# A change to a kernel

A Trainium2 kernel in raw Bass. Each change is traced through the code before it is run; then its result is given, and at the end why.

## The inputs

From the reference program:

~~~python
kernel_name = 'mk_macaron_d1_jaxref_r8_3e8491'
~~~

The reference program's inputs, by name, type and shape:

~~~text
L0_attn_x: float32 [8, 256, 256]
L0_attn_wq_idx: float32 [256, 2048]
L0_attn_wk_idx: float32 [256, 128]
L0_attn_w_iw: float32 [256, 16]
L0_attn_wq: float32 [256, 2048]
L0_attn_wk: float32 [256, 128]
L0_attn_wv: float32 [256, 128]
L0_attn_wo: float32 [2048, 256]
L0_ffn_gate_w: float32 [256, 8]
L0_ffn_w_gate: float32 [8, 256, 176]
L0_ffn_w_up: float32 [8, 256, 176]
L0_ffn_w_down: float32 [8, 176, 256]
L0_ffn_sw_gate: float32 [256, 352]
L0_ffn_sw_up: float32 [256, 352]
L0_ffn_sw_down: float32 [352, 256]
~~~

## The kernel

This version passes the check below. Parts that the changes do not touch are left out, as marked.

~~~python
import numpy as np
import concourse.bass as bass
import concourse.mybir as mybir
from contextlib import ExitStack
T = 2048
D = 256
NG = 4
GT = 512
NH = 16
# ... lines 10 to 15 stand in the diff
SCALE = float(128) ** -0.5
EPS = 1e-5
def segments(c):
    out, at = [], 128 * c
    while at < 128 * (c + 1):
        e = at // HE
        end = min(128 * (c + 1), HE * (e + 1))
# ... lines 23 to 32 stand in the diff
    ctx = ExitStack()
    with ctx:
# ... lines 35 to 63 stand in the diff
            prog[eng].append((fn, list(waits), None, 0))
        def pe(sem, waits, mms):
            for n, (o, l, r, start, stop) in enumerate(mms):
                def fn(e, o=o, l=l, r=r, start=start, stop=stop):
                    return e.matmul(o, l, r, start=start, stop=stop, skip_group_check=True)
                w = waits if n == 0 else ()
                if n == len(mms) - 1:
                    return op("pe", fn, w, sem)
                quiet("pe", fn, w)
        def three(o, pairs, first=True, last=True):
            seq = [q for lh, ll, rh, rl in pairs for q in ((lh, rh), (lh, rl), (ll, rh))]
            return [(o, a, b, first and i == 0, last and i == len(seq) - 1) for i, (a, b) in enumerate(seq)]
        def f(ap):
            return ap.bitcast(f32)
        def copy(eng, o, i, waits, sem=None):
            if eng == "act":
                return op("act", lambda e: e.activation(o, i, ACT.Copy), waits, sem)
            return op(eng, lambda e: e.tensor_copy(o, i), waits, sem)
        def tt(eng, o, a, b, alu, waits, sem=None):
            return op(eng, lambda e: e.tensor_tensor(o, a, b, alu), waits, sem)
        def load(dst, src, waits, sem):
# ... lines 85 to 91 stand in the diff
        def weight(src, n, dst, waits=(), eh="act", el="dve"):
            s = nst[0] % 2
            nst[0] += 1
            t = load(stage[:, s, 0:n], src, stage_free[s], f"w{s}")
            hi, lo = dst[:, 0:n], dst[:, n:2 * n]
            a = copy(eh, hi, stage[:, s, 0:n], [t, *waits], "split_" + eh)
            b = tt(el, lo, stage[:, s, 0:n], f(hi), ALU.subtract, [a], "split_" + el)
            stage_free[s] = [b]
            return b
        def norm(g, ready, xn, xn_free, eng="dve"):
            for i in range(4):
                t = op("dve", lambda e, i=i: e.bn_stats(st[:, i, :], X[:, 4 * g + i, :]), ready if i == 0 else [])
            for i in range(4):
                t = op("dve", lambda e, i=i: e.bn_aggr(mv[:, i, :], st[:, i, :]), [t] if i == 0 else [])
            a, b, y, v = nt[:, :, 0], nt[:, :, 1], nt[:, :, 3], mv[:, :, 1]
            t = op("dve", lambda e: e.tensor_scalar(a, v, EPS, None, ALU.add), [t])
            t = op("dve", lambda e: e.tensor_scalar(b.bitcast(i32), a.bitcast(i32), 1, None,
                                                    ALU.logical_shift_right), [t])
            t = op("dve", lambda e: e.tensor_scalar(y.bitcast(i32), b.bitcast(i32), -1.0, float(0x5f3759df),
                                                    ALU.mult, ALU.add), [t])
            for _ in range(3):
                t = tt(eng, b, y, y, ALU.mult, [t])
                t = tt(eng, b, b, a, ALU.mult, [t])
                t = op(eng, lambda e: e.tensor_scalar(b, b, -0.5, 1.5, ALU.mult, ALU.add), [t])
                t = tt(eng, y, y, b, ALU.mult, [t])
            for i in range(4):
                t = op(eng, lambda e, i=i: e.tensor_scalar(xn[:, i, :], X[:, 4 * g + i, :], mv[:, i, 0:1],
                                                           nt[:, i, 3:4], ALU.subtract, ALU.mult),
# ... lines 120 to 131 stand in the diff
                    else:
# ... lines 133 to 143 stand in the diff
            GH = sb(f"GH{n}", [128, 3, GT], f32r, fs)
            GL = sb(f"GL{n}", [128, 3, GT], f32r, fs)
            CB = sb(f"CB{n}", [128, 4, GT], f32, fs)
            LG = sb(f"LG{n}", [128, 4, NE], f32, fs)
            EX = sb(f"EX{n}", [128, 4, NE], f32, fs)
            G1 = sb(f"G1{n}", [128, 4, NE * NE], f32, fs)
# ... lines 150 to 157 left out
            GB, UB, YB, RB = (0, 1), (2, 3), (4, 5), (6, 7)
            s_free, tm_free, cb_free = [[], []], [[], []], [[] for _ in range(4)]
            gh_free = [[], [], []]
            ncb = [0]
            XR = {}
            comb = {}
# ... lines 164 to 175 stand in the diff
                mms = [(PS[6][:, NE * i:NE * i + NE], xf[:, dc, 128 * i:128 * i + 128], gw[:, dc, :], dc == 0, dc == 1)
                       for i in range(4) for dc in range(2)]
                tg = pe("pe_gate", [ta, t_gw] + free[6], mms)
                XR[g] = (ta, th, tl, tp, [tg, tl])
                lg = PS[6][:, 0:32].rearrange("p (t e) -> p t e", e=NE)
# ... lines 181 to 201 left out
                t = op("dve", lambda e: e.reciprocal(sm[:], sm[:]), [t])
                t = tt("dve", EX[:], EX[:], bc(sm), ALU.mult, [t])
                t = op("dve", lambda e: e.scalar_tensor_tensor(EX[:], RK[:], 2.0, EX[:], ALU.is_lt, ALU.mult), [t])
                lg_free[0] = [t]
# ... lines 206 to 212 stand in the diff
                ct_free[0] = [comb[g]]
            def combine_rows(g, c):
                k = ncb[0] % 4
                ncb[0] += 1
                for i, (p, rows, e) in enumerate(segments(c)):
                    src = scratch[NG * n + g].rearrange("(t e) q -> e t q", e=NE)[e:e + 1, :, :]
# ... lines 219 to 226 stand in the diff
                fetch(i)
            prep_route(0)
            tasks = [(g, i) for g in range(NG) for i in range(NC)]
            cbs = {}
            routed = [(g, i) for g, i in tasks if ORDER[i] < 11]
            down_q = {}
            def down(g, i, tok, k3):
                c = ORDER[i]
                w = slots[c]
                for a in range(4):
                    y = PS[YB[a // 2]][:, 256 * (a % 2):256 * (a % 2) + 256]
                    sl = slice(128 * a, 128 * a + 128)
                    mms = [(y, GH[:, k3, sl], w[:, 512:768]), (y, GH[:, k3, sl], w[:, 1280:1536]),
                           (y, GL[:, k3, sl], w[:, 512:768])]
                    mms = [(*m, i == 0 and a % 2 == 0 and q == 0, i == NC - 1 and q == 2) for q, m in enumerate(mms)]
                    wts = [*tok] if a == 0 else []
                    if i == 0:
                        wts = wts + free[YB[a // 2]]
                    t = pe("pe_down", wts, mms)
                gh_free[k3] = [t]
                if i == NC - 1:
                    for b in range(2):
                        xs = X[:, 4 * g + 2 * b:4 * g + 2 * b + 2, :]
                        y = PS[YB[b]][:, :].rearrange("p (t d) -> p t d", d=D)
                        tx = op("dve", lambda e, xs=xs, y=y: e.scalar_tensor_tensor(xs, y, 0.5, xs, ALU.mult, ALU.add),
                                [t], "xres")
                        free[YB[b]] = [tx]
# ... lines 254 to 260 stand in the diff
                    if g == 0 and i + ahead < NC:
                        fetch(i + ahead)
                    if i == 0 and g > 0:
                        for r in range(4):
# ... lines 265 to 299 left out
                if g is not None and g + 1 < NG:
# ... lines 301 to 304 left out
                    elif i == 6:
                        prep_route(g + 1)
                    elif i == 10:
                        prep_comb(g + 1)
# ... lines 309 to 314 stand in the diff
        def fetch1(n):
            c = ORDER[n]
            wt1[c] = weight(wf_in[c], 768, slots1[c])
            if n in (2, 5, 8):
# ... lines 319 to 329 left out
        xres = [None] * NG
        xn = xf[:, :, :].rearrange("p c (t d) -> p (c t) d", d=D)
        XR, normed = {}, {}
        def into_attention(i, free, xn_free):
            if i == 3:
                normed[0] = norm(0, [xres[0]], xn, xn_free)
# ... lines 336 to 342 stand in the diff
        fs = ExitStack()
        A = lambda name, shape, dt=f32: sb(name, shape, dt, fs)
        PTH = R1[:, 16384:17152].rearrange("p (h n) -> p h n", h=2)
        PTL = R1[:, 17152:17920].rearrange("p (h n) -> p h n", h=2)
        OH, OL = R1[:, 17920:18432], R1[:, 18432:18944]
# ... lines 348 to 354 left out
        VH, VL = A("VH", [128, 4, 128], f32r), A("VL", [128, 4, 128], f32r)
# ... lines 356 to 365 left out
        R = A("R", [128, 2, 384])
        I = A("I", [128, 768])
        IW = A("IW", [128, 4, NH])
        QIF = A("QIF", [128, 2, 128])
        QB, SB_, TB, OB, YB = 0, (1, 2), (3, 4), 5, (6, 7)
        free = {k: list(v) for k, v in free1.items()}
        t_wq = [weight(wq_in[k], 512, R1[:, 1024 * k:1024 * k + 1024], edge, "pool", "pool") for k in range(8)]
        t_wo = [weight(wo_in[k], 512, R1[:, 8192 + 1024 * k:8192 + 1024 * k + 1024], edge, "pool", "pool") for k in range(8)]
        xn_free = [[]]
# ... lines 375 to 468 left out
        def head(g, h, wsrc, wtok, F, H, L, wf_, sem, bank=QB):
# ... lines 470 to 476 left out
            t = pe(sem, [th, tl, wtok[k]] + free[bank], three(PS[bank][:, :], pairs))
            p2 = PS[bank][:, :].rearrange("p (b z n) -> p b z n", b=2, z=2)
            t1 = copy("act", F, p2[:, :, 0, :], [t] + rf[wf_], sem + "f")
            t2 = copy("act", H, p2[:, :, 1, :], rf[wf_], sem + "h")
            t3 = tt("dve", L, p2[:, :, 1, :], f(H), ALU.subtract, [t2] + rf[wf_], sem + "l")
            free[bank] = [t3]
            if h == NH - 1 and sem == "pe_q":
                xbuf_free[b] = [t]
            return [t1, t2, t3]
        def products(bank, b, F, H, L, KXF, KXH, KXL, waits, sem):
# ... lines 487 to 490 left out
            return pe(sem, waits + free[bank], mms)
# ... lines 492 to 524 left out
        SMT, PTT, OT, YT = {}, {}, {}, {}
# ... lines 526 to 561 left out
        def normalise(U):
# ... lines 563 to 573 left out
            SMT[U] = list(ts.values())
        def flip_p(U):
            k = U % 2
            for i in range(2):
# ... lines 578 to 584 stand in the diff
                    else:
                        quiet("pe", fn, w)
                th = copy("act", PTH[:, i, :], o[:, 0:384], [t] + rf["pt"], "pth")
                tl = tt("dve", PTL[:, i, :], o[:, 0:384], f(PTH[:, i, :]), ALU.subtract, [th] + rf["pt"], "ptl")
# ... lines 589 to 610 left out
        def wo(U):
# ... lines 612 to 630 left out
            rf["o"] = [t]
            if j == 7:
                xs = X[:, 4 * g + 2 * b:4 * g + 2 * b + 2, :]
                y = PS[bank][:, :].rearrange("p (t d) -> p t d", d=D)
# ... lines 635 to 646 stand in the diff
        idx_project(0, 0)
        for h in range(NH):
            if h + 1 < NH:
                idx_project(0, h + 1)
# ... lines 651 to 676 left out
        for U in range(64):
# ... lines 678 to 741 left out
            if u == 13:
                if g + 1 < NG:
                    pend = topk(g + 1)
                if g + 2 < NG:
                    flip_group(g + 2)
# ... lines 747 to 760 stand in the diff
            if U < 66:
                pv(U - 2)
            if U < 65:
                flip_p(U - 1)
        fs.close()
# ... lines 766 to 775 stand in the diff
        def run(e, name):
            seen = {}
            for fn, waits, sem, inc in prog[name]:
                for s, v in waits:
# ... lines 780 to 783 left out
                if sem is not None:
                    ins.then_inc(sems[sem], inc)
# ... lines 786 to 802 left out
def kernel(**inputs):
# ... lines 804 to 810 left out
    def chunked(w, s):
        w = _np.concatenate([w.transpose(1, 0, 2).reshape(D, NE * HE), s, _np.zeros((D, 32), w.dtype)], axis=1)
        return halves(w).reshape(128, 2, NC, 128).transpose(2, 0, 1, 3).reshape(NC, 128, 256)
    down = _np.concatenate([a["ffn_w_down"].reshape(NE * HE, D), a["ffn_sw_down"],
                            _np.zeros((32, D), a["ffn_w_down"].dtype)], axis=0).reshape(NC, 128, D)
    wf = _np.concatenate([chunked(a["ffn_w_gate"], a["ffn_sw_gate"]), chunked(a["ffn_w_up"], a["ffn_sw_up"]), down],
# ... lines 817 to 829 stand in the diff
        "wq_in": by_pairs(a["attn_wq"]),
        "wo_in": a["attn_wo"].reshape(8, 2, 128, D).transpose(0, 2, 1, 3).reshape(8, 128, 512),
    }
    nc = _bacc.Bacc("TRN2", target_bir_lowering=False, num_devices=1)
    args = []
    for name in arrays:
        arrays[name] = _np.ascontiguousarray(arrays[name])
        args.append(nc.dram_tensor(name, arrays[name].shape, _mybir.dt.from_np(arrays[name].dtype),
                                   kind="ExternalInput").ap())
    args.append(nc.dram_tensor("out_0", (T, D), _mybir.dt.float32, kind="ExternalOutput").ap())
# ... lines 840 to 842 left out
~~~

## The check

Each version is built for the chip and then run in the instruction-level simulator with its race detector on. The run must end, and the outputs must be finite and agree with the reference within bounds. A version can fail by a data race, a semaphore race, a deadlock, NaN or inf, wrong values, a read of memory that it has not written, or a refusal by the build. The simulator fills memory that was never written with NaN and refuses most reads of bytes that still belong to an earlier tile.

## Change 1, to the kernel above

~~~diff
--- before.py
+++ after.py
@@ -10,6 +10,9 @@
 NE = 8
 HE = 176
 NC = 14
+NT = 23
+BLOCK = 2432
+PLACES = [21504 + 4608, 21504 + 7040, 0, 2432, 4864, 8192, 10624, 13056]
 ORDER = [11, 12, 13, 0, 1, 2, 3, 4, 5, 6, 7, 8, 9, 10]
 NEG = -1e30
 MARK = -3e38
@@ -23,10 +26,11 @@
         out.append((at - 128 * c, end - at, e))
         at = end
     return out
-def macaron_kernel(nc, x, ident_in, less_in, gw_in, wf_in, wqi_in, ws_in, wiw_in, wq_in, wo_in, out):
+def macaron_kernel(nc, x, cst_in, row_in, tok_in, less_in, gw_in, wf_in, wex_in, wqi_in, ws_in, wiw_in, wq_in, wo_in, out):
     f32 = mybir.dt.float32
     f32r = mybir.dt.float32r
     i32 = mybir.dt.int32
+    u32 = mybir.dt.uint32
     ALU = mybir.AluOpType
     ACT = mybir.ActivationFunctionType
     AX = mybir.AxisListType
@@ -35,29 +39,49 @@
         def sb(name, shape, dt=f32, stack=ctx):
             return stack.enter_context(nc.sbuf_tensor(name, shape, dt))
         X = sb("X", [128, 16, D])
-        R1 = sb("R1", [128, 21504], f32r)
-        R2 = sb("R2", [128, 9728], f32r)
+        RR = sb("RR", [128, 31232], f32r)
+        R1, R2 = RR[:, 0:21504], RR[:, 21504:31232]
         stage = sb("stage", [128, 2, 768])
         xf = sb("xf", [128, 2, GT])
         xh = sb("xh", [128, 2, 2, GT], f32r)
         xl = sb("xl", [128, 2, 2, GT], f32r)
-        ident = sb("ident", [128, 128])
+        cst = sb("cst", [128, 256])
+        ident, upper = cst[:, 0:128], cst[:, 128:256]
+        ones = sb("ones", [128, 128])
+        IDX = sb("IDX", [128, 2, 2, 8], u32)
+        OFF = sb("OFF", [1, 2, 24], i32)
+        IDT = sb("IDT", [128, 2, NT], u32)
+        TID = sb("TID", [128, 16])
+        zero = sb("zero", [NT, 128])
         gw = sb("gw", [128, 2, NE])
         wiw = sb("wiw", [128, 2, NH])
         st = sb("st", [128, 4, 6])
         mv = sb("mv", [128, 4, 2])
         nt = sb("nt", [128, 4, 4])
         PS = [ctx.enter_context(nc.psum_tensor(f"ps{i}", [128, 512], f32)) for i in range(8)]
+        def dram(name, shape, dt=f32):
+            return nc.dram_tensor(name, shape, dt, kind="Internal").ap()
+        xnd = dram("xnd", [T, D])
+        tabs = [dram(f"tab{h}", [128 * NT, 1]) for h in range(2)]
+        ysd = [dram(f"ysd{h}", [128 * NT, D]) for h in range(2)]
         scratch = nc.dram_tensor("comb_scratch", [2 * NG, 32, 128], f32, kind="Internal").ap()
         prog = {e: [] for e in ("pe", "act", "dve", "pool", "sp")}
         count = {}
         last_of = {}
-        def op(eng, fn, waits=(), sem=None):
-            inc = 16 if eng == "sp" else 1
+        def carve(arena, at, shape):
+            v = arena[:, at:at + int(np.prod(shape))]
+            if len(shape) == 2:
+                v = v.rearrange("p (a b) -> p a b", b=shape[1])
+            elif len(shape) == 3:
+                v = v.rearrange("p (a b c) -> p a b c", b=shape[1], c=shape[2])
+            return v
+        def op(eng, fn, waits=(), sem=None, dma=False):
+            inc = 16 if eng == "sp" or dma else 1
             if sem is None:
                 sem = eng
             count[sem] = count.get(sem, 0) + inc
-            last_of[eng] = (sem, count[sem])
+            if not dma:
+                last_of[eng] = (sem, count[sem])
             prog[eng].append((fn, list(waits), sem, inc))
             return (sem, count[sem])
         def quiet(eng, fn, waits=()):
@@ -85,7 +109,7 @@
             return op("sp", lambda e: e.dma_start(dst, src), waits, sem)
         XT = [None] * NG
         XT[0] = load(X[:, 0:4, :], x[0:512, :].rearrange("(t p) d -> p t d", p=128), [], "x0")
-        t_id = load(ident[:], ident_in, [], "c0")
+        t_id = load(cst[:], cst_in, [], "c0")
         t_gw = load(gw[:], gw_in.rearrange("p (c e) -> p c e", c=2), [], "c1")
         stage_free = [[], []]
         nst = [0]
@@ -120,12 +144,12 @@
                        [t] + xn_free if i == 0 else [], "xn_" + eng)
             return t
         xbuf_free = [[], []]
-        def flip(g, xn, t_xn, banks, bank_free):
+        def flip(g, xn, t_xn, banks, bank_free, xf_free=()):
             pts = []
             for dc in range(2):
                 for i in range(4):
                     o, s = PS[banks[dc]][:, 128 * i:128 * i + 128], xn[:, i, 128 * dc:128 * dc + 128]
-                    fn = lambda e, o=o, s=s: e.transpose(o, s, ident[:])
+                    fn = lambda e, o=o, s=s: e.transpose(o, s, ident)
                     w = ([t_xn, t_id] if dc == 0 else []) + bank_free[dc] if i == 0 else []
                     if i == 3:
                         pts.append(op("pe", fn, w, "pe_xt"))
@@ -133,11 +157,11 @@
                         quiet("pe", fn, w)
             b = g % 2
             for dc in range(2):
-                ta = copy("act", xf[:, dc, :], PS[banks[dc]][:, :], [pts[1]], "xf")
+                ta = copy("act", xf[:, dc, :], PS[banks[dc]][:, :], [pts[1], *xf_free], "xf")
             th = copy("dve", xh[:, b, :, :], xf[:, :, :], [ta] + xbuf_free[b], "xh")
             tl = tt("dve", xl[:, b, :, :], xf[:, :, :], f(xh[:, b, :, :]), ALU.subtract, [th], "xl")
             return ta, th, tl, pts[1]
-        def ffn(n, res_ready, slots, wt, on_group, tail_loads, fetch, ahead, bank_free, ready0=None, hook=None):
+        def ffn(n, res_ready, slots, wt, on_group, tail_loads, fetch, ahead, bank_free, hook=None):
             xn = xf[:, :, :].rearrange("p c (t d) -> p (c t) d", d=D)
             S = sb(f"S{n}", [128, 2, GT], f32, fs)
             TM = sb(f"TM{n}", [128, 2, GT], f32, fs)
@@ -164,12 +188,9 @@
             lg_free, ct_free = [[]], [[]]
             nt_, rt = {}, {}
             def prep_norm(g):
-                nt_[g] = norm(g, res_ready(g), xn, XR[g - 1][4] if g else [], "pool" if n else "dve")
+                nt_[g] = norm(g, res_ready(g), xn, XR[g - 1][4] if g else [], "dve")
             def prep_flip(g):
-                if g == 0 and ready0:
-                    XR[g] = ready0
-                else:
-                    XR[g] = flip(g, xn, nt_[g], RB, [free[6], free[7]])
+                XR[g] = flip(g, xn, nt_[g], RB, [free[6], free[7]])
                 free[6] = free[7] = free[7] + [XR[g][0]]
             def prep_route(g):
                 ta, th, tl, tp = XR[g]
@@ -206,7 +227,7 @@
                 rt[g] = t
             def prep_comb(g):
                 t = pe("pe_gate", [rt[g], t_id] + free[7],
-                       [(PS[7][0:32, 0:128], EX[:, :, :].rearrange("p t e -> p (t e)"), ident[:], True, True)])
+                       [(PS[7][0:32, 0:128], EX[:, :, :].rearrange("p t e -> p (t e)"), ident, True, True)])
                 t = copy("act", CT[:], PS[7][0:32, 0:128], [t] + ct_free[0])
                 free[7] = [t]
                 comb[g] = load(scratch[NG * n + g], CT[:], [t], f"cs{g % 2}")
@@ -219,8 +240,7 @@
                     t = load(CB[p:p + rows, k, :].rearrange("p (t q) -> p t q", q=128),
                              src.to_broadcast([rows, 4, 128]), [comb[g]] + cb_free[k], f"cb{k}")
                 return k, t
-            if not ready0:
-                prep_norm(0)
+            prep_norm(0)
             fetch(0)
             prep_flip(0)
             for i in range(1, ahead):
@@ -254,7 +274,7 @@
                     on_group(g, tx)
                 return t
             last = None
-            for s, (g, i) in enumerate(tasks + [None, None]) if False else enumerate(tasks + [(None, None)] * 2):
+            for s, (g, i) in enumerate(tasks + [(None, None)] * 2):
                 if g is not None:
                     c = ORDER[i]
                     w = slots[c]
@@ -309,6 +329,345 @@
                 if g == NG - 1 and hook:
                     hook(i, free, XR[g][4])
             return free, [last]
+        def gather(dst, src, idx, waits, sem):
+            return op("pool", lambda e: e.indirect_dma_start(
+                out=dst, out_offset=None, in_=src, in_offset=bass.IndirectOffsetOnAxis(ap=idx, axis=0)),
+                waits, sem, dma=True)
+        t_ones = op("pool", lambda e: e.memset(ones[:], 1.0), [])
+        t_zero = op("pool", lambda e: e.memset(zero[:], 0.0), [])
+        t_tid = load(TID[:], tok_in, [], "c4")
+        zeroed = [load(tabs[h].rearrange("(a p) o -> a (p o)", p=128), zero[:], [t_zero], f"z{h}") for h in range(2)]
+        class Moe:
+            def __init__(self, FA, RA, base, ready, on_group, bank_free, edge, eng):
+                self.ready, self.on_group, self.eng = ready, on_group, eng
+                self.free = {k: list(bank_free.get(k, [])) for k in range(8)}
+                self.edge = edge
+                F = lambda at, *shape: carve(FA, at, shape)
+                self.SM_ = F(0, 2, GT)
+                self.TM = F(1024, 2, GT)
+                self.XS = F(0, 4, D)
+                self.S = F(1024, 2, 176)
+                self.G = F(1376, 2, 176)
+                self.YS = F(2048, 2, D)
+                self.GA = F(2560, 2, 2, D)
+                self.XN = F(base, 4, D)
+                b = base + 1024
+                v = {}
+                for name, shape in (("LG", (8, NE)), ("EX", (8, NE)), ("SEL", (8, NE)), ("C", (8, NE)), ("MS", (8, NE)),
+                                    ("CS", (9, NE)), ("RK", (8, NE)), ("NTI", (NE,)), ("NTF", (NE,)), ("BE", (NE,)),
+                                    ("IB", (NE,)), ("mx", (8,)), ("sm", (8,)), ("SH", (8,)), ("SS", (8,)),
+                                    ("G1", (4, 64)), ("G2", (4, 64)), ("ROW", (248,)), ("W2", (32,)),
+                                    ("SL", (2, 128))):
+                    v[name] = F(b, *shape)
+                    b += int(np.prod(shape))
+                assert b <= FA.shape[1], b
+                self.LG, self.EX, self.SEL, self.C, self.MS = v["LG"], v["EX"], v["SEL"], v["C"], v["MS"]
+                self.CS, self.RK, self.NTI, self.NTF, self.BE = v["CS"], v["RK"], v["NTI"], v["NTF"], v["BE"]
+                self.IB, self.mx, self.sm, self.SH, self.SS = v["IB"], v["mx"], v["sm"], v["SH"], v["SS"]
+                self.G1, self.G2, self.ROW, self.W2, self.SL = v["G1"], v["G2"], v["ROW"], v["W2"], v["SL"]
+                self.GH = carve(RA, 0, (3, GT))
+                self.GL = carve(RA, 1536, (3, GT))
+                self.XTH = carve(RA, 0, (3, D))
+                self.XTL = carve(RA, 768, (3, D))
+                self.GTH = carve(RA, 1536, (2, D))
+                self.GTL = carve(RA, 2048, (2, D))
+                self.t_row = load(self.ROW, row_in, edge, "row")
+                self.XR, self.nt = {}, {}
+                self.xn_free, self.xf_free = list(edge), []
+                self.lg = {}
+                self.stored = []
+                self.sm_free = [list(edge), list(edge)]
+                self.tm_free = [list(edge), list(edge)]
+                self.gh_free = [list(edge) for _ in range(3)]
+                self.xs_free = [list(edge) for _ in range(4)]
+                self.xt_free = [list(edge) for _ in range(3)]
+                self.s_free = [list(edge), list(edge)]
+                self.gt_free = [list(edge), list(edge)]
+                self.ys_free = [list(edge), list(edge)]
+                self.ga_free = [list(edge), list(edge)]
+                self.off, self.idt, self.idx, self.w2, self.tab = {}, {}, {}, {}, {}
+                self.ysd = {}
+                self.left = {g: 5 for g in range(NG)}
+                self.experts = []
+            def norm(self, g):
+                self.nt[g] = norm(g, self.ready(g) + self.edge, self.XN, self.xn_free, self.eng)
+                t = load(xnd[512 * g:512 * g + 512, :].rearrange("(t p) d -> p t d", p=128), self.XN,
+                         [self.nt[g]], f"xnd{g % 2}")
+                self.stored.append(t)
+                self.xn_free = [t]
+            def flip(self, g):
+                free = self.free
+                self.XR[g] = flip(g, self.XN, self.nt[g], (6, 7), [free[6], free[7]], self.xf_free)
+                free[6] = free[7] = [self.XR[g][0]]
+                self.xn_free = self.xn_free + [self.XR[g][3]]
+            def logits(self, g):
+                free, o = self.free, 4 * (g % 2)
+                ta, th, tl, tp = self.XR[g]
+                mms = [(PS[6][:, NE * i:NE * i + NE], xf[:, dc, 128 * i:128 * i + 128], gw[:, dc, :], dc == 0, dc == 1)
+                       for i in range(4) for dc in range(2)]
+                tg = pe("pe_gate", [ta, t_gw] + free[6], mms)
+                self.xf_free = [tg, tl]
+                LG, G1, G2 = self.LG[:, o:o + 4, :], self.G1, self.G2
+                t = copy("dve", LG, PS[6][:, 0:32].rearrange("p (t e) -> p t e", e=NE), [tg] + self.lg.get("free", []))
+                free[6] = [t]
+                four = [128, 4, NE, NE]
+                j_ = LG.rearrange("p t (o e) -> p t o e", o=1).to_broadcast(four)
+                e_ = LG.rearrange("p t (e o) -> p t e o", o=1).to_broadcast(four)
+                v = lambda a: a.rearrange("p t (e j) -> p t e j", j=NE)
+                t1 = tt("dve", v(G1), j_, e_, ALU.is_gt, [t])
+                t2 = tt("dve", v(G2), j_, e_, ALU.is_ge, [])
+                less = self.ROW[:, 184:248]
+                lb = less.rearrange("p (o n) -> p o n", o=1).to_broadcast([128, 4, 64])
+                t2 = tt("dve", G2, G2, lb, ALU.mult, [t2, self.t_row])
+                t2 = tt("dve", G1, G1, G2, ALU.max, [t2])
+                RK = self.RK[:, o:o + 4, :]
+                t2 = op("dve", lambda e: e.tensor_reduce(RK, v(G1), AX.X, ALU.add), [t2])
+                self.lg[g] = t2
+            def choose(self, h):
+                LG, EX, SEL, C, RK, mx, sm, CS = (self.LG, self.EX, self.SEL, self.C, self.RK, self.mx, self.sm, self.CS)
+                bc = lambda a: a.rearrange("p (t o) -> p t o", o=1).to_broadcast([128, 8, NE])
+                t = op("dve", lambda e: e.tensor_scalar(SEL, RK, 2.0, None, ALU.is_lt), [self.lg[2 * h + 1]])
+                tc = op("dve", lambda e: e.memset(CS[:, 0, :], 0.0), [])
+                ts = op("dve", lambda e: e.tensor_reduce(mx, LG, AX.X, ALU.max), [])
+                ts = tt("dve", EX, LG, bc(mx), ALU.subtract, [ts])
+                te = op("act", lambda e: e.activation(EX, EX, ACT.Exp), [ts])
+                for i in range(8):
+                    tc = tt("dve", CS[:, i + 1, :], CS[:, i, :], SEL[:, i, :], ALU.add, [tc, t])
+                tp = pe("pe_gate", [tc, t_id, t_ones] + self.free[6],
+                        [(PS[6][:, 0:72], ones[:], CS.rearrange("p t e -> p (t e)"), True, False),
+                         (PS[6][:, 0:64], upper, SEL.rearrange("p t e -> p (t e)"), False, True)])
+                t = op("dve", lambda e: e.tensor_reduce(sm, EX, AX.X, ALU.add), [te])
+                t = op("dve", lambda e: e.reciprocal(sm, sm), [t])
+                t = tt("dve", EX, EX, bc(sm), ALU.mult, [t])
+                t = op("dve", lambda e: e.scalar_tensor_tensor(C, EX, 0.5, SEL, ALU.mult, ALU.mult), [t])
+                self.placed = (tp, t)
+            def place(self, h):
+                SEL, C, MS, LG, NTI, NTF, BE, IB, SH, SS, ROW = (
+                    self.SEL, self.C, self.MS, self.LG, self.NTI, self.NTF, self.BE, self.IB, self.SH, self.SS, self.ROW)
+                tp, tw = self.placed
+                bc = lambda a: a.rearrange("p (t o) -> p t o", o=1).to_broadcast([128, 8, NE])
+                ts = lambda o, i, a, b, o1, o2, w: op("dve", lambda e: e.tensor_scalar(o, i, a, b, o1, o2), w)
+                nti = NTI.bitcast(i32)
+                t = ts(nti, PS[6][:, 64:72], 127.0, None, ALU.add, ALU.bypass, [tp])
+                t = ts(nti, nti, 7, None, ALU.logical_shift_right, ALU.bypass, [t])
+                t = copy("dve", NTF, nti, [t])
+                m = self.G1[:, 0, :].rearrange("p (e j) -> p e j", j=NE)
+                less = ROW[:, 184:248].rearrange("p (e j) -> p e j", j=NE)
+                t = tt("dve", m, less, NTF.rearrange("p (o j) -> p o j", o=1).to_broadcast([128, NE, NE]), ALU.mult, [t])
+                t = op("dve", lambda e: e.tensor_reduce(BE, m, AX.X, ALU.add), [t])
+                ti = tt("dve", IB, BE, NTF, ALU.add, [t])
+                t = ts(BE, BE, 128.0, 1.0, ALU.mult, ALU.add, [ti])
+                pos = PS[6][:, 0:64].rearrange("p (t e) -> p t e", e=NE)
+                t = tt("dve", MS, pos, BE.rearrange("p (o e) -> p o e", o=1).to_broadcast([128, 8, NE]), ALU.add, [t])
+                self.free[6] = [t]
+                t = tt("dve", MS, MS, SEL, ALU.mult, [t])
+                t1 = op("dve", lambda e: e.tensor_reduce(SH, MS, AX.X, ALU.max), [t])
+                t2 = op("dve", lambda e: e.tensor_reduce(SS, MS, AX.X, ALU.add), [])
+                idx = IDX[:, h, :, :]
+                t1 = ts(idx[:, 0, :], SH, -1.0, None, ALU.add, ALU.bypass, [t1])
+                t2 = op("dve", lambda e: e.scalar_tensor_tensor(idx[:, 1, :], SS, -1.0, SH, ALU.add, ALU.subtract), [t2])
+                self.idx[h] = t2
+                w2 = self.W2.rearrange("p (h k t) -> p h k t", h=2, k=2)
+                t = tt("dve", LG, MS, bc(SH), ALU.is_equal, [tw])
+                t = tt("dve", LG, LG, C, ALU.mult, [t])
+                t3 = op("dve", lambda e: e.tensor_reduce(w2[:, h, 0, :], LG, AX.X, ALU.add), [t])
+                t = tt("dve", C, C, LG, ALU.subtract, [t])
+                t = op("dve", lambda e: e.tensor_reduce(w2[:, h, 1, :], C, AX.X, ALU.add), [t])
+                self.w2[h] = t
+                cm = self.G2[0:1, :, :].rearrange("p a b -> p (a b)")[:, 0:7 * NT].rearrange("p (j e) -> p j e", e=7)
+                jv = ROW[0:1, 0:161].rearrange("p (j e) -> p j e", e=7)
+                ibv = IB[0:1, 0:7].rearrange("p (o e) -> p o e", o=1).to_broadcast([1, NT, 7])
+                st_ = ROW[0:1, 161:168].rearrange("p (o e) -> p o e", o=1).to_broadcast([1, NT, 7])
+                t = tt("dve", cm, ibv, jv, ALU.is_le, [t, self.t_row])
+                t = tt("dve", cm, cm, st_, ALU.mult, [t])
+                offf = self.EX[0:1, :, :].rearrange("p a b -> p (a b)")[:, 0:NT]
+                t = op("dve", lambda e: e.tensor_reduce(offf, cm, AX.X, ALU.add), [t])
+                self.off[h] = ts(OFF[0:1, h, 0:NT], offf, float(PLACES[0]), None, ALU.add, ALU.bypass, [t])
+                self.lg["free"] = [self.off[h]]
+                for i in range(8):
+                    for k in range(2):
+                        t = op("pool", lambda e, i=i, k=k: e.indirect_dma_start(
+                            out=tabs[h], out_offset=bass.IndirectOffsetOnAxis(ap=IDX[:, h, k, i:i + 1], axis=0),
+                            in_=TID[:, 8 * h + i:8 * h + i + 1], in_offset=None),
+                            [t1, self.idx[h], t_tid, zeroed[h]] if i + k == 0 else [], f"tab{h}", dma=True)
+                self.tab[h] = load(self.SL[0:NT, h, :], tabs[h].rearrange("(a p) o -> a (p o)", p=128), [t], f"slot{h}")
+            def turn_ids(self, h):
+                t = pe("pe_gate", [self.tab[h], t_id] + self.free[6],
+                       [(PS[6][:, 0:NT], self.SL[0:NT, h, :], ident[0:NT, 0:NT], True, True)])
+                t = copy("dve", IDT[:, h, :], PS[6][:, 0:NT], [t])
+                self.free[6] = self.idt[h] = [t]
+            def shared(self, groups, slots, wt, between):
+                free = self.free
+                tasks = [(g, i) for g in groups for i in range(3)]
+                queue = {}
+                for s, (g, i) in enumerate(tasks + [(None, None)] * 2):
+                    if g is not None:
+                        w = slots[i]
+                        ta, th, tl, tp = self.XR[g]
+                        b = g % 2
+                        toks = []
+                        for z in range(2):
+                            bk = 2 * z + s % 2
+                            pairs = [(w[:, z * 256 + dc * 128:z * 256 + dc * 128 + 128],
+                                      w[:, 768 + z * 256 + dc * 128:768 + z * 256 + dc * 128 + 128],
+                                      xh[:, b, dc, :], xl[:, b, dc, :]) for dc in range(2)]
+                            toks.append(pe("pe_gu", [th, tl, wt[i]] + free[bk], three(PS[bk][:, :], pairs)))
+                        if i == 2:
+                            xbuf_free[b] = [toks[1]]
+                        k2, k3 = s % 2, s % 3
+                        S, TM, GH, GL = self.SM_[:, k2, :], self.TM[:, k2, :], self.GH[:, k3, :], self.GL[:, k3, :]
+                        t = op("act", lambda e, S=S, gb=s % 2: e.activation(S, PS[gb][:, :], ACT.Silu),
+                               [toks[0]] + self.sm_free[k2], "silu")
+                        free[s % 2] = [t]
+                        t = tt("dve", TM, S, PS[2 + s % 2][:, :], ALU.mult, [t, toks[1]] + self.tm_free[k2])
+                        free[2 + s % 2] = [t]
+                        self.sm_free[k2] = [t]
+                        t1 = copy("act", GH, TM, [t] + self.gh_free[k3], "gh")
+                        t2 = tt("dve", GL, TM, f(GH), ALU.subtract, [t1, *self.gh_free[k3]], "gl")
+                        self.tm_free[k2] = [t2]
+                        queue[s] = (g, i, [t1, t2], k3)
+                    if s - 2 in queue:
+                        self.shared_down(slots, *queue.pop(s - 2))
+                    if between:
+                        between.pop(0)()
+                for lst in (self.xs_free, self.s_free, self.xt_free, self.gt_free):
+                    for q in lst:
+                        q += [last_of["dve"], last_of["pe"]]
+            def shared_down(self, slots, g, i, toks, k3):
+                w, free = slots[i], self.free
+                for a in range(4):
+                    bk = 4 + a // 2
+                    y = PS[bk][:, 256 * (a % 2):256 * (a % 2) + 256]
+                    sl = slice(128 * a, 128 * a + 128)
+                    mms = [(y, self.GH[:, k3, sl], w[:, 512:768]), (y, self.GH[:, k3, sl], w[:, 1280:1536]),
+                           (y, self.GL[:, k3, sl], w[:, 512:768])]
+                    mms = [(*m, i == 0 and a % 2 == 0 and q == 0, i == 2 and q == 2) for q, m in enumerate(mms)]
+                    wts = (toks if a == 0 else []) + (free[bk] if i == 0 else [])
+                    t = pe("pe_down", wts, mms)
+                self.gh_free[k3] = [t]
+                if i == 2:
+                    for b in range(2):
+                        xs = X[:, 4 * g + 2 * b:4 * g + 2 * b + 2, :]
+                        y = PS[4 + b][:, :].rearrange("p (t d) -> p t d", d=D)
+                        tx = op("dve", lambda e, xs=xs, y=y: e.scalar_tensor_tensor(xs, y, 0.5, xs, ALU.mult, ALU.add),
+                                [t], "xres")
+                        free[4 + b] = [tx]
+                    self.done(g, tx)
+            def done(self, g, t):
+                self.left[g] -= 1
+                if self.left[g] == 0:
+                    self.on_group(g, t)
+            def fetch_x(self, h, j):
+                k = j % 4
+                return gather(self.XS[:, k, :], xnd, IDT[:, h, j:j + 1],
+                              [*self.idt[h], *self.stored] + self.xs_free[k], f"xs{k}")
+            def sparse(self, h, between):
+                free = self.free
+                regs, xt, gt = {}, {}, {}
+                xs = {j: self.fetch_x(h, j) for j in range(3)}
+                def turn_x(j):
+                    k = j % 3
+                    for dc in range(2):
+                        fn = lambda e, dc=dc: e.transpose(PS[0][:, 128 * dc:128 * dc + 128],
+                                                          self.XS[:, j % 4, 128 * dc:128 * dc + 128], ident)
+                        if dc == 0:
+                            quiet("pe", fn, [xs[j], t_id] + free[0])
+                        else:
+                            t = op("pe", fn, [], "pe_t")
+                    self.xs_free[j % 4] = [t]
+                    th = copy("act", self.XTH[:, k, :], PS[0][:, 0:256], [t] + self.xt_free[k], "xth")
+                    tl = tt("dve", self.XTL[:, k, :], PS[0][:, 0:256], f(self.XTH[:, k, :]), ALU.subtract,
+                            [th] + self.xt_free[k], "xtl")
+                    free[0] = [tl]
+                    xt[j] = [th, tl]
+                def hidden(j):
+                    k, bk, ks = j % 3, 1 + j % 2, j % 2
+                    def take(e):
+                        regs[j] = e.value_load(OFF[0:1, h, j:j + 1], min_val=0, max_val=max(PLACES))
+                    prog["pe"].append((take, [self.off[h]], None, 0))
+                    seq = []
+                    for dc in range(2):
+                        H, L = (a[:, k, 128 * dc:128 * dc + 128] for a in (self.XTH, self.XTL))
+                        seq += [(H, 352 * dc), (H, 704 + 352 * dc), (L, 352 * dc)]
+                    for q, (l, o) in enumerate(seq):
+                        fn = lambda e, l=l, o=o, q=q: e.matmul(PS[bk][:, 0:352], l, RR[:, bass.ds(regs[j] + o, 352)],
+                                                               start=q == 0, stop=q == 5, skip_group_check=True)
+                        if q == 5:
+                            t = op("pe", fn, [], "pe_h")
+                        else:
+                            quiet("pe", fn, xt[j] + self.experts + free[bk] if q == 0 else [])
+                    self.xt_free[k] = [t]
+                    ts = op("act", lambda e: e.activation(self.S[:, ks, :], PS[bk][:, 0:176], ACT.Silu),
+                            [t] + self.s_free[ks], "silu")
+                    tm = tt("dve", self.G[:, ks, :], self.S[:, ks, :], PS[bk][:, 176:352], ALU.mult,
+                            [ts] + self.s_free[ks])
+                    free[bk] = [tm]
+                    gt[j] = [tm]
+                def turn_g(j):
+                    ks = j % 2
+                    for z in range(2):
+                        fn = lambda e, z=z: e.transpose(PS[3][0:88, 128 * z:128 * z + 128],
+                                                        self.G[:, ks, 88 * z:88 * z + 88], ident)
+                        if z == 0:
+                            quiet("pe", fn, gt[j] + free[3])
+                        else:
+                            t = op("pe", fn, [], "pe_t")
+                    self.s_free[ks] = [t]
+                    th = copy("act", self.GTH[0:88, ks, :], PS[3][0:88, 0:256], [t] + self.gt_free[ks], "gth")
+                    tl = tt("dve", self.GTL[0:88, ks, :], PS[3][0:88, 0:256], f(self.GTH[0:88, ks, :]), ALU.subtract,
+                            [th] + self.gt_free[ks], "gtl")
+                    free[3] = [tl]
+                    gt[j] = [th, tl]
+                def down(j):
+                    ks, bk = j % 2, 4 + j % 2
+                    seq = []
+                    for z in range(2):
+                        H, L = (a[0:88, ks, 128 * z:128 * z + 128] for a in (self.GTH, self.GTL))
+                        seq += [(H, 1408 + 256 * z), (H, 1920 + 256 * z), (L, 1408 + 256 * z)]
+                    for q, (l, o) in enumerate(seq):
+                        fn = lambda e, l=l, o=o, q=q: e.matmul(PS[bk][:, 0:256], l, RR[0:88, bass.ds(regs[j] + o, 256)],
+                                                               start=q == 0, stop=q == 5, skip_group_check=True)
+                        if q == 5:
+                            t = op("pe", fn, [], "pe_d")
+                        else:
+                            quiet("pe", fn, gt[j] + free[bk] if q == 0 else [])
+                    self.gt_free[ks] = [t]
+                    t = copy("dve" if j % 2 else "act", self.YS[:, ks, :], PS[bk][:, 0:256], [t] + self.ys_free[ks],
+                             "ys" + "ab"[j % 2])
+                    free[bk] = [t]
+                    t = load(ysd[h][128 * j:128 * j + 128, :], self.YS[:, ks, :], [t], f"yst{ks}")
+                    self.ys_free[ks] = [t]
+                    self.ysd[h, ks] = t
+                turn_x(0)
+                turn_x(1)
+                for j in range(NT + 2):
+                    if j + 3 < NT:
+                        xs[j + 3] = self.fetch_x(h, j + 3)
+                    if j < NT:
+                        hidden(j)
+                    if 0 <= j - 1 < NT:
+                        turn_g(j - 1)
+                    if j >= 2:
+                        down(j - 2)
+                    if j + 2 < NT:
+                        turn_x(j + 2)
+                    if between:
+                        between.pop(0)()
+                for lst in (self.sm_free, self.tm_free, self.gh_free):
+                    for q in lst:
+                        q += [last_of["dve"], last_of["pe"]]
+            def collect(self, h, i):
+                k, tile = i % 2, 8 * h + i
+                w2 = self.W2.rearrange("p (h k t) -> p h k t", h=2, k=2)
+                for r in range(2):
+                    t = gather(self.GA[:, k, r, :], ysd[h], IDX[:, h, r, i:i + 1],
+                               [self.ysd[h, 0], self.ysd[h, 1], self.idx[h]] + self.ga_free[k], f"ga{k}{r}")
+                    tx = op("dve", lambda e, r=r: e.scalar_tensor_tensor(
+                        X[:, tile, :], self.GA[:, k, r, :], w2[:, h, r, i:i + 1], X[:, tile, :], ALU.mult, ALU.add),
+                        [t, self.w2[h]] + ([self.prior] if r else []), "xres")
+                    self.prior = tx
+                self.ga_free[k] = [tx]
+                self.done(tile // 4, tx)
         fs = ExitStack()
         slots1 = {c: R1[:, 1536 * c:1536 * c + 1536] for c in range(NC)}
         wt1 = {}
@@ -336,7 +695,7 @@
             if i == 7:
                 XR[0] = flip(0, xn, normed[0], (6, 7), [free[6], free[7]])
                 free[6] = free[7] = [XR[0][0]]
-        free1, last1 = ffn(0, lambda g: [XT[g]], slots1, wt1, after_group1, [], fetch1, 3, {}, None, into_attention)
+        free1, last1 = ffn(0, lambda g: [XT[g]], slots1, wt1, after_group1, [], fetch1, 3, {}, into_attention)
         t_iw, t_small, t_wqi = late["iw"], late["small"], late["wqi"]
         fs.close()
         edge = [last_of[e] for e in ("pe", "act", "dve")]
@@ -578,7 +937,7 @@
                 o = PS[TB[i]]
                 srcs = [SP[:, k, i, 0:128], SP[:, k, i, 128:256], SP[:, k, i, 256:384]]
                 for z, s_ in enumerate(srcs):
-                    fn = lambda e, o=o, z=z, s_=s_: e.transpose(o[:, 128 * z:128 * z + 128], s_, ident[:])
+                    fn = lambda e, o=o, z=z, s_=s_: e.transpose(o[:, 128 * z:128 * z + 128], s_, ident)
                     w = SMT[U] + free[TB[i]] if z == 0 else []
                     if z == 2:
                         t = op("pe", fn, w, "pe_t")
@@ -635,12 +994,14 @@
                 tx = tt("dve", xs, xs, y, ALU.add, [t], "xres")
                 free[bank] = [tx]
                 xres[g] = tx
-        slots2, wt2 = {}, {}
-        for n, c in enumerate(ORDER):
-            slots2[c] = R2[:, 1536 * n:1536 * n + 1536] if n < 6 else R1[:, 1536 * (n - 6):1536 * (n - 6) + 1536]
-        def fetch2(n):
-            if n >= 6:
-                wt2[ORDER[n]] = weight(wf_in[ORDER[n]], 768, slots2[ORDER[n]], q_edge if n < 11 else edge2)
+        slots2 = [R2[:, 1536 * i:1536 * i + 1536] for i in range(3)]
+        wt2, experts2 = [], []
+        def shared2(i, waits):
+            wt2.append(weight(wf_in[11 + i], 768, slots2[i], waits, "pool", "pool"))
+        def expert2(e, part, waits, eh="pool", el="pool"):
+            at = PLACES[e]
+            n, o = (704, 0) if part == 0 else (512, 704)
+            experts2.append(weight(wex_in[e][:, o:o + n], n, RR[:, at + 2 * o:at + 2 * o + 2 * n], waits, eh, el))
         project(0, 0)
         weights_of_heads(0)
         do_norm(1)
@@ -747,14 +1108,18 @@
                 if g == NG - 2:
                     r2_edge = [(s, count[s]) for s in ("pe_qi", "pe_k", "pe_v")]
             if g == NG - 1:
-                if u % 2 == 1 and u < 12:
-                    n = u // 2
-                    wt2[ORDER[n]] = weight(wf_in[ORDER[n]], 768, slots2[ORDER[n]],
-                                           [*r2_edge, ("pe_k", count["pe_k"]), ("pe_v", count["pe_v"])], "pool", "pool")
+                if 1 <= u < 15:
+                    r2 = [*r2_edge, ("pe_k", count["pe_k"]), ("pe_v", count["pe_v"])]
+                    if u % 2 == 1:
+                        if u < 6:
+                            shared2(u // 2, r2)
+                        else:
+                            expert2((u - 7) // 4, (u - 7) // 2 % 2, r2)
                 if u == 4:
                     t2n = norm(0, [xres[0]], xn, xn_free[0], "pool")
+                    t2s = load(xnd[0:512, :].rearrange("(t p) d -> p t d", p=128), xn, [t2n], "xnd0")
                 if u == 10:
-                    ready2 = flip(0, xn, t2n, SB_, [free[SB_[0]], free[SB_[1]]])
+                    ready2 = flip(0, xn, t2n, SB_, [free[SB_[0]], free[SB_[1]]], [t2s])
                     free[SB_[0]] = free[SB_[1]] = [ready2[0]]
         for U in (64, 65, 66):
             wo(U - 3)
@@ -766,10 +1131,39 @@
         q_edge = [("pe_q", count["pe_q"])]
         edge2 = [last_of[e] for e in ("pe", "act", "dve")]
         fs = ExitStack()
+        FA = sb("FA", [128, 6250], f32, fs)
+        RA = sb("RA", [128, 3072], f32r, fs)
         def store(g, t):
             outs.append(load(out[512 * g:512 * g + 512, :].rearrange("(t p) d -> p t d", p=128),
                              X[:, 4 * g:4 * g + 4, :], [t], f"out{g}"))
-        ffn(1, lambda g: [xres[g], *edge2], slots2, wt2, store, edge2, fetch2, 6, {k: edge2 for k in range(8)}, ready2)
+        m = Moe(FA, RA, 3584, lambda g: [xres[g]], store, {k: edge2 for k in range(8)}, edge2, "dve")
+        m.XR[0] = ready2
+        m.stored.append(t2s)
+        m.logits(0)
+        def nothing():
+            pass
+        def both(*fs):
+            def go():
+                for q in fs:
+                    q()
+            return go
+        load_E = [lambda e=e, p=p: expert2(e, p, q_edge if e < 5 else edge2, "act", "dve")
+                  for e in range(2, NE) for p in range(2)]
+        prep = [lambda: m.norm(1), lambda: m.flip(1), lambda: m.logits(1), lambda: m.choose(0), lambda: m.place(0),
+                lambda: m.norm(2), lambda: m.flip(2), lambda: m.logits(2), lambda: m.norm(3)]
+        LE = [load_E[2 * i:2 * i + 2] for i in range(6)]
+        fill = [both(p, *(LE[i] if i < 6 else [])) for i, p in enumerate(prep)]
+        m.shared([0], slots2, wt2, fill[:5])
+        fill = fill[5:]
+        m.shared([1], slots2, wt2, fill[:4])
+        m.shared([2], slots2, wt2, [lambda: m.flip(3), lambda: m.logits(3), lambda: m.choose(1),
+                                   both(lambda: m.place(1), lambda: m.turn_ids(0))])
+        m.experts = experts2
+        m.sparse(0, [])
+        m.turn_ids(1)
+        m.sparse(1, [nothing] * 4 + [q for i in range(8) for q in (lambda i=i: m.collect(0, i), nothing)])
+        m.shared([3], slots2, wt2, [both(lambda i=i: m.collect(1, 2 * i), lambda i=i: m.collect(1, 2 * i + 1))
+                                    for i in range(4)])
         fs.close()
         sems = {s: ctx.enter_context(nc.semaphore(f"s_{s}")) for s in count}
         block = ctx.enter_context(nc.Block())
@@ -817,13 +1211,23 @@
                          axis=2)
     def by_pairs(w):
         return halves(w).reshape(128, 2, 8, 2, 128).transpose(2, 0, 3, 1, 4).reshape(8, 128, 512)
+    gu = _np.concatenate([a["ffn_w_gate"], a["ffn_w_up"]], axis=2).reshape(NE, 2, 128, 2 * HE)
+    gu = gu.transpose(0, 2, 1, 3).reshape(NE, 128, 4 * HE)
+    dn = a["ffn_w_down"].reshape(NE, 2, 88, D).transpose(0, 2, 1, 3).reshape(NE, 88, 2 * D)
+    dn = _np.concatenate([dn, _np.zeros((NE, 40, 2 * D), dn.dtype)], axis=1)
+    wex = _np.concatenate([gu, dn], axis=2)
+    less = _np.arange(NE)[None, :] < _np.arange(NE)[:, None]
+    row = _np.concatenate([_np.repeat(_np.arange(NT), 7), _np.diff(PLACES), _np.zeros(16), less.reshape(64)])
     arrays = {
         "x_in": a["attn_x"].reshape(T, D),
-        "ident_in": _np.eye(128, dtype=_np.float32),
+        "cst_in": _np.concatenate([_np.eye(128), _np.triu(_np.ones((128, 128)), 1)], axis=1).astype(_np.float32),
+        "row_in": _np.broadcast_to(row.astype(_np.float32), (128, 248)),
+        "tok_in": _np.arange(T, dtype=_np.float32).reshape(16, 128).T,
         "less_in": _np.broadcast_to((_np.arange(NE)[None, :] < _np.arange(NE)[:, None]).astype(_np.float32).reshape(1, 64),
                                     (128, 64)),
         "gw_in": halves(a["ffn_gate_w"]).reshape(128, 2 * NE),
         "wf_in": wf,
+        "wex_in": wex,
         "wqi_in": by_pairs(a["attn_wq_idx"]),
         "ws_in": _np.concatenate([halves(a[k]).reshape(128, 256) for k in ("attn_wk_idx", "attn_wk", "attn_wv")], axis=1),
         "wiw_in": halves(a["attn_w_iw"]).reshape(128, 2 * NH),
~~~

### Trace

1. Hunks, in order.
 - Constants NT, BLOCK, PLACES; new inputs cst, row, tok, wex.
 - R1/R2 become views of one `RR`; `ident` becomes half of `cst`; new ones, IDX, OFF, IDT, TID, zero; DRAM xnd, tabs, ysd.
 - `carve`; `op` gains `dma`.
 - `flip` gains `xf_free`; `ffn` loses `ready0`; ident edits.
 - New `Moe` class: norm, flip, logits, choose, place, turn_ids, shared, sparse, collect; banks 0-7, FA and RA views.
 - The second ffn's weight slots become `shared2`/`expert2`; attention's last group loads the shared slots and experts 0 and 1 and stores rows 0 to 511 of xnd.
 - The second ffn becomes a schedule of Moe calls.
 - Host arrays for the new inputs.

2. Space. Persistent bytes per partition: X 16384, RR 124928, stage 6144, xf 4096, xh and xl 16384, cst 1024, ones 512, IDX 128, OFF 192, IDT 184, TID 64, zero 512, gw 64, wiw 128, st 96, mv 32, nt 64: 170936. FA 25000 and RA 12288 give 208224. The Trainium skill's SBUF page gives about 208 KiB usable, so this fits by about 4,600. Inside FA, base 3584+1024 = 4608, and the small fields sum to 1568, ending at 6176 of 6250. The attention total cannot be formed; growth there is about 2.1 KB.

3. Do the expert blocks collide? A block is 1408+1024 = 2432. Experts 0 and 1 lie at 26112..28544..30976, behind three slots 21504..26112; experts 2-4 end at 7296, under 8192, waiting `q_edge`; experts 5-7 end at 15488, waiting `edge2`. Offsets `352*dc`, `704+352*dc`, `1408+256*z`, `1920+256*z` match how `weight` lays hi then lo. The largest read ends at 28544+2432 = 30976. In attention u=1,3,5 call shared2(0..2); u=7,9,11,13 give experts (0,0),(0,1),(1,0),(1,1). Closed, apart from unseen readers of R2, which `r2` names.

4. Routing arithmetic. Tokens per half 1024, picks 2048; tiles at most floor((2048+8*127)/128) = 23 = NT. `ones` times CS slice 0..7 gives earlier-tile totals, slice 8 the expert total; `upper` (k<m) adds earlier partitions. MS = position + 128*BE + 1; SH-1 is the larger slot and SS-1-SH the smaller, both zero-based. `cm` counts ends `<= j` and weights them with diff(PLACES), so unused tiles take expert 7. C carries the 0.5. Values agree with the old combine.

5. Unwritten reads? tabs is zeroed before the scatters (`zeroed[h]`), so an empty slot names token 0. `self.stored` holds t2s and the three norm stores, so all xnd is written. ysd rows 0..2943 are all stored. Closed.

6. Shared names. XS aliases SM_, S and G alias TM, XTH aliases GH. The end of `shared` adds last dve and last pe to those free lists; the act writes of SM_ and GH precede dve ops that waited for them. The end of `sparse` does the reverse for sm_free, tm_free, gh_free. The lists cover both directions.

7. Semaphores. tab0: sixteen scatters, 256, and the load waits the full 256. xnd0: t2s 16, norm(2) 32, chained on t2s through the flip that waits it and `edge2`; xnd1: norm(3) is chained through xn_free on norm(2) and norm(1). yst0/yst1: each store follows ys_free, the previous store. No wait is met by a mixture of increments. Scatter targets are distinct slots.

8. Banks. In `turn_x` the dve read of PS[0] waits `th`; in `hidden` the dve read waits `ts`; `turn_g` likewise; `down` has one reader. PS[6] between choose and place has no other user: choose(0) at step 3 and place(0) at step 4 of shared([0]). Every wait names an op emitted earlier, so the queues cannot form a cycle.

9. Trace `collect`. For r=1 the line `([self.prior] if r else [])` orders the read of X after the r=0 write on the same engine. For r=0 the X tile was last written by `shared_down`; for halves 0 and 1 in groups 0 to 2 that lies many waited dve ops back. Closed there.

10. Group 3 is reversed: `m.shared([3], ...)` runs collect(1,2i), collect(1,2i+1) at s=0..3, while `shared_down(3, i=2)` is popped at s=4, after them. Is its read of X ordered? By hand, dve queue at the end: collect(1,7) r=0 writes X tile 15; r=1 waits prior and writes tile 15; then s=4: `tx` b=0 on tiles 12,13, and `tx` b=1 on X[:, 14:16, :], both reading and writing. Their only wait is `[t]`, the pe_down token.

11. Does `t` carry the order? At s=4 the pe_down matmuls wait `toks` of s=2 (gh, gl), issued before collect(1,4) in that same step; `free[bk]` is waited only for i==0. PE waits on nothing later from dve. Tiles 12, 13 and 14 are safe, because collect(1,7) r=1 waited its r=0 token, after all of them. Tile 15's last write, collect(1,7) r=1, has its token only in `self.prior`, `ga_free` and `done`; no later collect waits on it and the xres op does not. One op, b=0, stands between.

12. Does queue order suffice? The Trainium skill's VectorE page says the drain does not make a same-engine read-after-write safe, and lists a semaphore as what makes it so; it also says one intervening op removed staleness in measurements, which makes wrong values unlikely but gives no semaphore order. The surrounding code puts a token on such reads, as with `[th]` before xl and `prior` here.

13. Remaining places: host layouts (`gu`, `dn`, `row` = 161+7+16+64 = 248) match; argument order matches; `between` lists are consumed in 5, 5, 5, 25 and 5 steps.

14. Forecast: the main fault is the unordered read-after-write on X tile 15 by the last xres of group 3, met on every schedule as far as semaphores show. The chief doubt is whether the detector accepts queue order across one intervening op. Values should otherwise agree. A data race is the likeliest first failure.

Verdict before the run: it fails with a data race (chance of passing: 42 in 100).

### Result

The version failed with a data race.

~~~text
RaceCondition: Single-core race (core 0)
READ(X) without proper synchronization with prior op WRITE(X) which is DVE instruction #2618, but this READ is only synchronized with DVE instructions through #2617.
Prior Instruction I-17828 : DVE TensorScalarPtr wait:S[s_xres]>=53 out=[dt.float32@X_set+3840:[[4096, 128], [1, 256]]] in=[dt.float32@FA_set+3328:[[6250, 128], [1, 256]], dt.float32@FA_set+5919:[[6250, 128], [1, 1]], dt.float32@X_set+3840:[[4096, 128], [1, 256]]] op0=AluOpType.mult reverse0=False op1=AluOpType.add reverse1=False apply_transpose=False is_tensor_scalar_addr=False is_scalar_tensor_tensor=True is_tensor_tensor_scan=False negate_second_output=False  update:S[s_xres]++1
Current Instruction I-17831 : DVE TensorScalarPtr out=[dt.float32@X_set+3584:[[4096, 128], [1, 512]]] in=[dt.float32@ps5_set:[[512, 128], [1, 512]], 0.5, dt.float32@X_set+3584:[[4096, 128], [1, 512]]] op0=AluOpType.mult reverse0=False op1=AluOpType.add reverse1=False apply_transpose=False is_tensor_scalar_addr=False is_scalar_tensor_tensor=True is_tensor_tensor_scan=False negate_second_output=False  update:S[s_xres]++1
~~~

## Trying a fix

Steps 10 and 11 found it. DVE #2618 (I-17828) is collect(1,7) r=1, writing tile 15 at X+3840; I-17831 is group 3's b=1 `tx`, reading 512 columns from X+3584, with no wait printed. `shared_down` must wait for `self.prior`, once one exists.

~~~diff
--- before.py
+++ after.py
@@ -377,4 +377,5 @@
                 self.lg = {}
                 self.stored = []
+                self.prior = None
                 self.sm_free = [list(edge), list(edge)]
                 self.tm_free = [list(edge), list(edge)]
@@ -551,5 +552,5 @@
                         y = PS[4 + b][:, :].rearrange("p (t d) -> p t d", d=D)
                         tx = op("dve", lambda e, xs=xs, y=y: e.scalar_tensor_tensor(xs, y, 0.5, xs, ALU.mult, ALU.add),
-                                [t], "xres")
+                                [t] + ([self.prior] if self.prior else []), "xres")
                         free[4 + b] = [tx]
                     self.done(g, tx)
~~~

Both group 3 updates now wait for the r=1 token of collect(1,7), which covers tile 15 and everything before it. Groups 0 to 2 run before any collect, so `self.prior` is None there and nothing changes. The awaited op lies earlier in the same queue, so no cycle arises, and no space is added. Only these updates and the last store follow the reported race. The remaining risk is in the values, which the abort left uncompared. Chance of passing: 88 in 100.

The patched version passed the check.

The pass bears out that the token missing from group 3's updates was the fault; the check compared the values too (the patched version was not run on a chip). The patch cures the fault for the check but orders more than needed: b=0 updates tiles 12 and 13, already covered, and need not wait for the r=1 op. "Only these updates and the last store follow the reported race" is false of b=0, which precedes the reported read.

## Why change 1 failed

The rule comes from the message: queue order on DVE does not count as order, so a read-modify-write there needs an explicit drain before it, or a waited token that covers the last write of its bytes, waited on by the op itself or by an earlier op in its queue. Before the change the second ffn updated each tile of `X` once, from sums over all chunks in PSUM, so no second updater stood close behind the first. On a chip the VectorE page's measurement, that one intervening DVE op removes the staleness, applies: the b=0 op stands between (not run).

On a chip. Only the checker objects to this; by the code and the pages no harm to the result on a chip follows (not run).

The trace in hindsight. The forecast was right, and by the true cause. Steps 10 and 11 decide it and hold. The result settles the doubt of steps 12 and 14: the checker does not accept queue order across the intervening op. Space is settled by the build, which comes before the run. The failing run does not settle values, since it stopped at the race; the patched version's pass supports them, and with them the R2 edges on the schedule that ran. Step 3 left the R2 readers open because their lines are left out.

To carry over. When a change adds a second updater of a shared accumulator tile on the same engine, PE matmuls apart, check for each read-modify-write that an explicit drain, or its own waits or those of earlier ops in its queue, direct or through another engine, cover the tile's last write in the new schedule, the final one of a series included.
